# A change to a kernel

A Trainium2 kernel in raw Bass. Each change is traced through the code before it is run; then its result is given, and at the end why.

## The inputs

The reference program's inputs, by name, type and shape:

~~~text
L0_attn_a_x: float32 [8, 256, 128]
L0_attn_a_in_proj_w: float32 [512, 128]
L0_attn_a_in_proj_b: float32 [512]
L0_attn_a_conv_w: float32 [256, 1, 4]
L0_attn_a_conv_b: float32 [256]
L0_attn_a_x_proj_w: float32 [40, 256]
L0_attn_a_dt_proj_w: float32 [256, 8]
L0_attn_a_dt_proj_b: float32 [256]
L0_attn_a_A_log: float32 [256, 16]
L0_attn_a_D_param: float32 [256]
L0_attn_a_out_proj_w: float32 [128, 256]
L0_attn_a_out_proj_b: float32 [128]
L0_attn_b_W: float32 [384, 128]
L0_attn_b_b: float32 [384]
L0_ffn_w_qr: float32 [4, 128]
L0_ffn_w_kvr: float32 [4, 128]
L0_ffn_w_q: float32 [4, 512, 128]
L0_ffn_w_kv: float32 [4, 1024, 128]
L0_ffn_w_out: float32 [4, 128, 512]
L0_ffn_null_kv: float32 [2, 4, 8, 1, 64]
L0_ffn_null_token: float32 [1, 1, 128]
L1_attn_a_W_qk: float32 [128, 128]
L1_attn_a_W_v: float32 [128, 128]
L1_attn_a_alibi_slope: float32 [1]
L1_attn_b_w_attn: float32 [384, 128]
L1_attn_b_w_proj: float32 [128, 128]
L1_ffn_W_r: float32 [128, 128]
L1_ffn_W_k: float32 [128, 128]
L1_ffn_W_v: float32 [128, 128]
L1_ffn_mu_r: float32 [128]
L1_ffn_mu_k: float32 [128]
L2_attn_a_Wq: float32 [128, 128]
L2_attn_a_bq: float32 [128]
L2_attn_a_Wk: float32 [128, 128]
L2_attn_a_bk: float32 [128]
L2_attn_a_Wv: float32 [128, 128]
L2_attn_a_bv: float32 [128]
L2_attn_a_Wo: float32 [128, 128]
L2_attn_a_bo: float32 [128]
L2_attn_a_R: float32 [8, 8]
L2_attn_b_Wq: float32 [128, 128]
L2_attn_b_bq: float32 [128]
L2_attn_b_Wk: float32 [128, 128]
L2_attn_b_bk: float32 [128]
L2_ffn_router_w: float32 [128, 8]
L2_ffn_router_b: float32 [8]
L2_ffn_w1: float32 [8, 128, 512]
L2_ffn_b1: float32 [8, 512]
L2_ffn_w2: float32 [8, 512, 128]
L2_ffn_b2: float32 [8, 128]
L2_ffn_ow1: float32 [128, 512]
L2_ffn_ob1: float32 [512]
L2_ffn_ow2: float32 [512, 128]
L2_ffn_ob2: float32 [128]
L3_attn_a_Wq: float32 [1024, 128]
L3_attn_a_bq: float32 [1024]
L3_attn_a_Wk: float32 [1024, 128]
L3_attn_a_bk: float32 [1024]
L3_attn_a_Wv: float32 [1024, 128]
L3_attn_a_bv: float32 [1024]
L3_attn_a_Wo: float32 [128, 1024]
L3_attn_a_bo: float32 [128]
L3_attn_b_Wq: float32 [128, 128]
L3_attn_b_Wk: float32 [128, 128]
L3_attn_b_Wv: float32 [128, 128]
L3_attn_b_Wo: float32 [128, 128]
L3_ffn_in_proj_w: float32 [4, 384, 128]
L3_ffn_in_proj_b: float32 [4, 384]
L3_ffn_out_proj_w: float32 [4, 128, 128]
L3_ffn_out_proj_b: float32 [4, 128]
L3_ffn_ln1_w: float32 [4, 128]
L3_ffn_ln1_b: float32 [4, 128]
L3_ffn_lin1_w: float32 [4, 512, 128]
L3_ffn_lin1_b: float32 [4, 512]
L3_ffn_lin2_w: float32 [4, 128, 512]
L3_ffn_lin2_b: float32 [4, 128]
L3_ffn_ln2_w: float32 [4, 128]
L3_ffn_ln2_b: float32 [4, 128]
L3_ffn_gate_w: float32 [4, 128]
L3_ffn_gate_b: float32 [4]
~~~

## The kernel

This version passes the check below. Parts that the changes do not touch are left out, as marked.

~~~python
from contextlib import ExitStack
import concourse.bass as bass
import numpy as np
from concourse import mybir
F32 = mybir.dt.float32
BF16 = mybir.dt.bfloat16
ALU = mybir.AluOpType
ACT = mybir.ActivationFunctionType
AX_X = mybir.AxisListType.X
P = 128
B, T, D = 8, 256, 128
TT = T // P
# ... lines 13 to 26 left out
    def sem(self, name):
        s = self.nc.alloc_semaphore(f"{self.name}_{name}")
        self.sems.append(s)
        return s
# ... lines 31 to 37 left out
class Steps:
    def __init__(self, eng, sem):
        self.eng, self.sem, self.n = eng, sem, 0
# ... lines 41 to 43 left out
    def wait(self):
        self.eng.wait_ge(self.sem, self.n)
# ... lines 46 to 48 left out
    def restart(self):
        self.wait()
        self.eng.sem_clear(self.sem)
        self.n = 0
def layer_norm_stage(nc, g, name, big=None, have=0):
    first = TT * have
    groups = [range(t, min(t + 4, NT)) for t in range(first, NT, 4)]
    with Stage(nc, name) as st:
# ... lines 57 to 64 left out
        with nc.Block() as block:
# ... lines 66 to 75 left out
            def _(dve):
                for c in range(len(groups) + 1):
                    if c < len(groups):
                        for t in groups[c]:
                            dve.bn_stats(stats[:, t, :], g.x[:, t, :]).then_inc(stats_done, 1)
                        for t in groups[c]:
                            dve.wait_ge(stats_done, t - first + 1)
# ... lines 83 to 89 left out
            def _(pool):
# ... lines 91 to 93 left out
                for c, group in enumerate(groups):
                    tiles = slice(group[0], group[-1] + 1)
                    pool.wait_ge(aggr_done, group[-1] - first + 1)
# ... lines 97 to 101 left out
            def _(pe):
                for t in range(NT):
                    if t >= first:
                        pe.wait_ge(h_done, t - first + 1)
# ... lines 106 to 128 left out
class SlotPlan:
    H, HD, HP, NC = 16, 8, 4, 4
    KEYS = {None: ((0, 256), (0, 256)), "causal": ((0, 128), (0, 256)), "window": ((0, 128), (64, 256))}
    MASKED = {"causal": ((0, 128), (128, 256)), "window": ((0, 128), (64, 256))}
    QUERIES = {None: ((0, 256), (0, 256)), "causal": ((0, 256), (128, 256)), "window": ((0, 192), (128, 256))}
    def __init__(self, units, early, late, extra, mask=None, first=(), maxima=True):
        self.units, self.U, self.mask = units, units * self.NC, mask
        self.lag = 1 if mask is None else 2
        self.steps = range(-1, self.U + extra)
        self.tables = early, late
# ... lines 139 to 145 stand in the diff
            if maxima and u + 1 < self.U:
                order.append(("m", u + 1))
            order += self.late(u)
        self.number = {item: n for n, item in enumerate(order)}
    def items(self, u, table):
        unit, c = divmod(u, self.NC)
        return [(what, unit + rel) for what, rel in table.get(c, ()) if 0 <= unit + rel < self.units
                and (rel <= 0 or unit >= 0)]
    def early(self, u):
        return self.items(u, self.tables[0])
    def late(self, u):
        return self.items(u, self.tables[1])
    def at(self, kt):
        return slice(kt * self.n[0], kt * self.n[0] + self.n[kt])
    def pair(self, first, p):
        n = 2 * ((first + p) % 3)
        return slice(n, n + 2)
    def scores_at(self, u, p):
        return self.pair(4 * u - 2, p)
    def turned_at(self, u, p):
        return self.pair(4 * u + 4, p)
    def turns(self, u, c):
        r = u // self.NC + 2
        return r if 0 <= u < self.U and u % self.NC == c and r < self.units else None
    def behind(self, u, c, rel):
        r = u // self.NC - rel
        return r if u % self.NC == c and 0 <= r < self.units else None
    def ends(self, j):
        return j // self.NC if 0 <= j < self.U and j % self.NC == self.NC - 1 else None
class SlotSems:
    def __init__(self, st):
        self.zeroed = st.sem("zeroed")
        self.v_zeroed = st.sem("v_zeroed")
        self.qk_first = [st.sem(f"qk_first{c}") for c in range(4)]
        self.cut = st.sem("cut")
        self.x_mm = st.sem("x_mm")
        self.x_used = st.sem("x_used")
        self.stored = st.sem("stored")
        self.qk_in = st.sem("qk_in")
        self.scored = st.sem("scored")
# ... lines 186 to 195 left out
class BatchNorms:
    def __init__(self, st, first=0, name="ln"):
        self.first = first
# ... lines 199 to 207 left out
    def moments_dve(self, dve, g, r):
        n = r - self.first
        if n >= 2:
            dve.wait_ge(self.h_ready, n - 1)
        for t in range(TT):
            dve.bn_stats(self.stats[:, n % 2, t, :], g.x[:, TT * r + t, :]).then_inc(self.stats_done, 1)
        for t in range(TT):
            dve.wait_ge(self.stats_done, TT * n + t + 1)
            ins = dve.bn_aggr(self.mv[:, n % 2, t, :], self.stats[:, n % 2, t, :])
        ins.then_inc(self.var_ready, 1)
    def power_pool(self, pool, g, r):
        n = r - self.first
# ... lines 220 to 225 left out
    def apply_dve(self, dve, g, r):
        n = r - self.first
        dve.wait_ge(self.rstd_ready, n + 1)
        for t in range(TT):
            ins = dve.tensor_scalar(g.h[:, TT * r + t, :], g.x[:, TT * r + t, :], self.mv[:, n % 2, t, 0:1],
                                    self.rstd[:, n % 2, t:t + 1], ALU.subtract, ALU.mult)
        ins.then_inc(self.h_ready, 1)
    def rest_dve(self, dve, g):
        for r in range(self.first, min(self.first + 2, B)):
            self.moments_dve(dve, g, r)
        for r in range(self.first, B):
            self.apply_dve(dve, g, r)
            if r + 2 < B:
                self.moments_dve(dve, g, r + 2)
    def turn_pe(self, pe, g, r, to):
        if r >= self.first:
            pe.wait_ge(self.h_ready, r - self.first + 1)
# ... lines 243 to 247 left out
        self.qk = st.sb("qk", [P, 2, 2, a.NC, T])
# ... lines 249 to 261 left out
def slot_setup_pool(pool, a, b):
    pool.memset(b.negm[:], 0.0).then_inc(b.sems.zeroed, 1)
    pool.memset(b.qk[:, 1, 0, :, :], 0.0).then_inc(b.sems.zeroed, 1)
def slot_setup_act(act, g, a, b):
    for n in range(2):
        act.activation(b.qk[:, n, 1, :, :].rearrange("p c (t k) -> p (c t) k", t=TT),
                       g.ones[:].unsqueeze(1).to_broadcast([P, a.NC * TT, P]), ACT.Copy, scale=g.w("slot_one"))\
           .then_inc(b.sems.zeroed, 1)
def slot_setup_q_dve(dve, a, b):
    dve.memset(b.qk[:, 0, 0, :, :], 0.0).then_inc(b.sems.zeroed, 1)
def slot_setup_v_dve(dve, a, b):
    s = b.sems
    dve.memset(b.v[:], 0.0).then_inc(s.v_zeroed, 1)
    dve.wait_ge(s.v_zeroed, 1)
    dve.memset(b.v[:, :, :, :, a.HD:a.HD + 1], 1.0).then_inc(s.zeroed, 1)
def slot_wait_qk(eng, s, r, c):
    if r == 0:
        eng.wait_ge(s.qk_first[c], 64)
    elif c == 0:
        eng.wait_ge(s.qk_in, 64 * r)
def slot_store_sp(sp, a, b, scratch, r):
    s = b.sems
    sp.wait_ge(s.x_used, a.number[("qk", r)] + 1)
    if r == 0:
        sp.wait_ge(s.zeroed, 6)
        for c in range(a.NC):
            for h in range(a.HP):
                rows = 32 * c + a.HD * h
                sp.dma_start(b.qk[32 * h:32 * h + a.HD, 0, :, c, :], b.pk[rows:rows + a.HD, 0, :, :])\
                  .then_inc(s.qk_first[c], 16)
        return
    if r >= 3:
        slot_wait_qk(sp, s, r - 2, 0)
    sp.dma_start(scratch[r % 2], b.pk[:, r % 2, :, :].rearrange("p n t -> p (n t)")).then_inc(s.stored, 16)
    sp.wait_ge(s.stored, 16 * r)
    if r >= 2:
        sp.wait_ge(s.st_mm, 2 * a.NC * (r - 1))
    of = scratch[r % 2].rearrange("(c h e) (n t) -> h e n c t", c=a.NC, h=a.HP, n=2)
    for h in range(a.HP):
        sp.dma_start(b.qk[32 * h:32 * h + a.HD, r % 2, :, :, :], of[h]).then_inc(s.qk_in, 16)
def slot_x_pe(pe, a, b, item):
    n = a.number[item]
    if n:
        pe.wait_ge(b.sems.x_used, n)
def slot_front_pe(pe, a, b, h, item, wq, wk, wv):
# ... lines 307 to 313 left out
    last.then_inc(b.sems.x_mm, 1)
def slot_front_act(act, a, b, item, bq, bk, scale):
    s = b.sems
    what, r = item
    act.wait_ge(s.x_mm, a.number[item] + 1)
    if what == "qk":
        if r == 2:
            for c in range(a.NC):
                slot_wait_qk(act, s, 0, c)
        elif r >= 3:
            act.wait_ge(s.stored, 16 * (r - 2))
        act.activation(b.pk[:, r % 2, 0, :], b.X[:, 0:T], ACT.Identity, bias=bq, scale=scale)
        act.activation(b.pk[:, r % 2, 1, :], b.X[:, T:2 * T], ACT.Identity, bias=bk).then_inc(s.x_used, 1)
    else:
        if r == 0:
            act.wait_ge(s.zeroed, 6)
        act.activation(b.v[:, r % 2, :, :, 0:a.HD], b.X[:, 0:T].rearrange("p (t h e) -> p t h e", t=TT, h=a.H),
                       ACT.Copy).then_inc(s.x_used, 1)
def slot_scores_pe(pe, g, a, b, u):
    s = b.sems
    r, c = divmod(u, a.NC)
    slot_wait_qk(pe, s, r, c)
# ... lines 336 to 339 left out
    S = [b.R[:, a.scores_at(u, h // 2), :][:, h % 2, :] for h in range(a.HP)]
    for t in range(TT):
        lo, hi = a.keys[t]
        for h in range(a.HP):
            rows = slice(32 * h, 32 * (h + 1))
            last = pe.matmul(S[h][:, t * T:t * T + hi - lo], b.qk[rows, r % 2, 0, c, t * P:(t + 1) * P],
                             b.qk[rows, r % 2, 1, c, lo:hi], start=(t == 0), stop=(a.mask is None and t == TT - 1),
                             skip_group_check=True, tile_position=(32 * h, 0))
            if a.mask is None and t == TT - 1 and h % 2:
                last.then_inc(s.scored, 1)
    if a.mask is not None:
        for h in range(a.HP):
            for t in range(TT):
                lo, hi = a.masked[t]
                at = t * T + lo - a.keys[t][0]
                last = pe.matmul(S[h][:, at:at + hi - lo], g.ident_bf[:], g.masks[a.mask][:, t, lo:hi],
                                 start=False, stop=(t == TT - 1), skip_group_check=True)
            if h % 2:
                last.then_inc(s.scored, 1)
def slot_turned_scores_pe(pe, a, b, u):
    s = b.sems
    r, c = divmod(u, a.NC)
    pe.wait_ge(s.x_used, a.number[("m", u)] + 1)
# ... lines 363 to 375 left out
def slot_pv_pe(pe, a, b, j):
    s = b.sems
    r, c = divmod(j, a.NC)
    if c == 0:
        pe.wait_ge(s.x_used, a.number[("v", r)] + 1)
    pe.wait_ge(s.expd if a.mask is None else s.masked, 2 * (j + 1))
# ... lines 382 to 390 left out
def slot_turn_max_pe(pe, g, a, b, u):
# ... lines 392 to 396 left out
    last.then_inc(s.x_mm, 1)
# ... lines 398 to 403 left out
def slot_turn_o_pe(pe, g, a, b, item):
# ... lines 405 to 409 left out
    last.then_inc(b.sems.x_mm, 1)
def slot_project_pe(pe, a, b, item, wo):
# ... lines 412 to 414 left out
    last.then_inc(b.sems.x_mm, 1)
# ... lines 416 to 423 left out
def slot_cut_pool(pool, a, b, u):
    s = b.sems
    for p in range(2):
# ... lines 427 to 430 left out
        if a.mask == "window":
# ... lines 432 to 438 left out
def slot_max_dve(dve, a, b, u, p):
    s = b.sems
    dve.wait_ge(s.scored, 2 * u + p + 1)
    S = b.R[:, a.scores_at(u, p), :]
    at = slice(64 * p + a.HD, 64 * p + a.HD + 33, 32)
    if a.mask is None:
# ... lines 445 to 452 left out
def slot_add_max_dve(dve, a, b, u):
    s = b.sems
    r, c = divmod(u, a.NC)
    dve.wait_ge(s.x_mm, a.number[("m", u)] + 1)
    dve.tensor_tensor(b.qA[:, u % 2, :], b.qk[:, r % 2, 0, c, :], b.X[:, 0:T], ALU.add).then_inc(s.x_used, 1)
def slot_norm_dve(dve, a, b, j):
# ... lines 459 to 462 left out
    dve.reciprocal(b.rden[:, j % 2, :, :], tk[:, :, :, a.HD]).then_inc(s.recip, 1)
    dve.wait_ge(s.recip, j + 1)
    dve.tensor_tensor(b.o[:, r % 2, :, 32 * c:32 * (c + 1)].rearrange("p t (h e) -> p t h e", h=a.HP),
                      tk[:, :, :, 0:a.HD],
                      b.rden[:, j % 2, :, :].unsqueeze(3).to_broadcast([P, TT, a.HP, a.HD]), ALU.mult)\
       .then_inc(s.o_norm, 1)
def slot_attention_stage(nc, g, name, W, scale, mask=None, project=False, have=0, leave=0):
# ... lines 470 to 476 stand in the diff
    with Stage(nc, name) as st:
        b = SlotBuffers(st, a)
        s = b.sems
        ln = BatchNorms(st, have)
        nx = BatchNorms(st, 0, "next")
        bqs = st.sb("bqs", [P, 1])
# ... lines 483 to 487 left out
        with nc.Block() as block:
# ... lines 489 to 493 left out
            def _(pool):
                for r in range(have, 2):
                    ln.power_pool(pool, g, r)
                slot_setup_pool(pool, a, b)
                for u in range(U + 2):
                    if u < U and mask is not None:
                        slot_cut_pool(pool, a, b, u)
                    if (r := a.turns(u, 1)) is not None and r >= have:
                        ln.power_pool(pool, g, r)
# ... lines 503 to 509 left out
                    if (r := a.behind(u, *POWER)) is not None and r < leave:
                        nx.power_pool(pool, g, r)
            @block.tensor
            def _(pe):
                def other(item):
                    if item[0] == "h":
                        slot_x_pe(pe, a, b, item)
                        ln.turn_pe(pe, g, item[1], b.X).then_inc(s.x_mm, 1)
                    elif item[0] in ("qk", "v"):
                        slot_front_pe(pe, a, b, hT[item[1]], item, wq, wk, wv)
                    elif item[0] == "t":
# ... lines 521 to 523 left out
                for item in a.first:
                    other(item)
                pe.wait_ge(s.zeroed, 6)
                for u in a.steps:
# ... lines 528 to 531 left out
                    for item in a.early(u):
# ... lines 533 to 539 left out
                    for item in a.late(u):
                        other(item)
            @block.scalar
            def _(act):
                def other(item):
                    if item[0] == "t":
                        act.wait_ge(s.x_mm, a.number[item] + 1)
                        act.activation(b.oT[:], b.X[:, 0:T], ACT.Copy).then_inc(s.x_used, 1)
                    elif item[0] == "h":
                        act.wait_ge(s.x_mm, a.number[item] + 1)
                        act.activation(hT[item[1]], b.X[:, 0:T], ACT.Copy).then_inc(s.x_used, 1)
                    elif item[0] != "y":
# ... lines 552 to 557 left out
                for item in a.first:
                    other(item)
                for u in a.steps:
                    if 0 <= u - a.lag < U:
                        slot_out_act(act, a, b, u - a.lag)
                    for item in a.early(u):
                        other(item)
                    if 0 <= u < U:
                        slot_exp_act(act, a, b, u, 0)
                        slot_exp_act(act, a, b, u, 1)
                    for item in a.late(u):
# ... lines 569 to 580 stand in the diff
                            slot_max_dve(dve, a, b, u + 1, p)
                    for item in a.early(u):
                        if item[0] == "y":
                            r = item[1]
                            dve.wait_ge(s.x_mm, a.number[item] + 1)
                            xb = g.x[:, TT * r:TT * r + TT, :]
                            dve.tensor_tensor(xb, xb, b.X[:, 0:T].rearrange("p (t d) -> p t d", t=TT), ALU.add)\
                               .then_inc(s.x_used, 1)
# ... lines 589 to 591 left out
                    if 0 <= j < U:
                        r, c = divmod(j, NC)
                        if c == 0 and r >= 2:
                            if project:
                                dve.wait_ge(s.x_mm, a.number[("t", r - 2)] + 1)
# ... lines 597 to 599 left out
                    if (r := a.turns(u, 1)) is not None and r >= have:
                        ln.moments_dve(dve, g, r)
                    if (r := a.turns(u, 2)) is not None and r >= have:
                        ln.apply_dve(dve, g, r)
                    if (r := a.behind(u, *MOMENTS)) is not None and r < leave:
                        if project:
                            dve.wait_ge(s.x_used, a.number[("y", r)] + 1)
                        else:
                            dve.wait_ge(x_done, r + 1)
                        nx.moments_dve(dve, g, r)
                    if (r := a.behind(u, *APPLY)) is not None and r < leave:
# ... lines 611 to 622 stand in the diff
        self.pk = st.sb("pk", [P, 2, 2 * T])
        self.ex = st.sb("ex", [P, 2 * T])
        self.v = st.sb("v", [P, 2, TT, a.H, 32])
        self.sT = st.sb("sT", [P, a.lag + 1, a.HP, TT * a.n[0]])
        self.oc = st.sb("oc", [P, 2, T])
        self.rden = st.sb("rden", [P, 2, TT, a.HP])
        self.o = st.sb("o", [P, 2, TT, D])
        self.oT = st.sb("oT", [P, T])
        self.S = st.ps("S", [P, a.HP, 512])
        self.X = st.ps("X", [P, 512])
# ... lines 633 to 642 stand in the diff
        b = LinearBuffers(st, a)
        s = b.sems
        ln = BatchNorms(st, have)
        nx = BatchNorms(st, 0, "next")
        wq, wk, wv, wo = (g.w("L1b_" + n) for n in ("wq", "wk", "wv", "wo"))
        hT = [g.hT[:, r * T:(r + 1) * T] for r in range(B)]
        def diagonal(t, p):
            return t[:, 2 * p:2 * p + 2, :].rearrange("p h (k q) -> p (h k) q", k=TT)[:, :, 0:P]
        with nc.Block() as block:
            @block.sync
            def _(sp):
                for r in range(B):
                    sp.wait_ge(s.phi, r + 1)
                    if r == 0:
                        sp.wait_ge(s.zeroed, 3)
                        for c in range(NC):
                            for h in range(HP):
                                rows = 32 * c + a.HD * h
                                sp.dma_start(b.qk[32 * h:32 * h + a.HD, 0, :, c, :],
                                             b.pk[rows:rows + a.HD, 0, :].rearrange("p (n t) -> p n t", n=2))\
# ... lines 663 to 689 stand in the diff
            @block.tensor
            def _(pe):
                def other(item):
                    if item[0] == "h":
                        slot_x_pe(pe, a, b, item)
                        ln.turn_pe(pe, g, item[1], b.X).then_inc(s.x_mm, 1)
                    elif item[0] in ("qk", "v"):
                        slot_front_pe(pe, a, b, hT[item[1]], item, wq, wk, wv)
                    elif item[0] == "t":
                        slot_turn_o_pe(pe, g, a, b, item)
                    else:
# ... lines 701 to 707 stand in the diff
                    for kt in range(TT):
                        lo, hi = a.queries[kt]
                        for h in range(HP):
                            rows = slice(32 * h, 32 * (h + 1))
                            last = pe.matmul(b.S[:, h, a.at(kt)],
                                             b.qk[rows, r % 2, 1, c, kt * P:(kt + 1) * P], b.qk[rows, r % 2, 0, c, lo:hi],
                                             start=True, stop=True, skip_group_check=True, tile_position=(32 * h, 0))
                            if kt == TT - 1 and h % 2:
                                last.then_inc(s.scored, 1)
                def values(j):
                    r, c = divmod(j, NC)
                    if c == 0:
                        pe.wait_ge(s.x_used, a.number[("v", r)] + 1)
                    pe.wait_ge(s.low_masked, j + 1)
# ... lines 722 to 738 left out
                for item in a.first:
                    other(item)
                for u in a.steps:
# ... lines 742 to 744 left out
                    for item in a.early(u):
# ... lines 746 to 750 left out
                    for item in a.late(u):
                        other(item)
            @block.scalar
            def _(act):
                def other(item):
                    what, r = item
                    if what == "y":
                        return
                    act.wait_ge(s.x_mm, a.number[item] + 1)
                    if what == "qk":
                        if r:
# ... lines 762 to 768 stand in the diff
                        act.activation(b.pk[:, r % 2, :], b.X[:], ACT.Relu).then_inc(s.x_used, 1)
                    elif what == "v":
                        if r == 0:
                            act.wait_ge(s.zeroed, 3)
                        act.activation(b.v[:, r % 2, :, :, 0:a.HD],
                                       b.X[:, 0:T].rearrange("p (t h e) -> p t h e", t=TT, h=a.H), ACT.Copy)\
                           .then_inc(s.x_used, 1)
                    else:
                        to = b.oT[:] if what == "t" else hT[r]
                        act.activation(to, b.X[:, 0:T], ACT.Copy).then_inc(s.x_used, 1)
                for item in a.first:
                    other(item)
                for u in a.steps:
# ... lines 782 to 785 left out
                    for item in a.early(u):
                        other(item)
                    if 0 <= u < U:
                        act.wait_ge(s.scored, 2 * u + 2)
                        act.activation(b.sT[:, u % (a.lag + 1), 2:4, 0:a.width], b.S[:, 2:4, 0:a.width],
                                       ACT.Copy).then_inc(s.high_copied, 1)
                    for item in a.late(u):
                        other(item)
            @block.vector
            def _(dve):
                def phi(r):
                    dve.wait_ge(s.bent, r + 1)
                    dve.wait_ge(s.x_used, a.number[("qk", r)] + 1)
                    dve.scalar_tensor_tensor(out=b.pk[:, r % 2, :], in0=b.ex[:], scalar=1.0, in1=b.pk[:, r % 2, :],
                                             op0=ALU.min, op1=ALU.add).then_inc(s.phi, 1)
                def mask_low(u):
                    dve.wait_ge(s.scored, 2 * u + 1)
# ... lines 803 to 807 left out
                    ins.then_inc(s.low_masked, 1)
                def norm(j):
# ... lines 810 to 812 left out
                    dve.tensor_scalar(b.rden[:, j % 2, :, :], tk[:, :, :, a.HD], 1e-6, None, ALU.add).then_inc(s.den, 1)
                    dve.wait_ge(s.den, j + 1)
                    dve.reciprocal(b.rden[:, j % 2, :, :], b.rden[:, j % 2, :, :]).then_inc(s.recip, 1)
                    dve.wait_ge(s.recip, j + 1)
                    if c == 0 and r >= 2:
                        dve.wait_ge(s.x_mm, a.number[("t", r - 2)] + 1)
                    dve.tensor_tensor(b.o[:, r % 2, :, 32 * c:32 * (c + 1)].rearrange("p t (h e) -> p t h e", h=HP),
# ... lines 820 to 832 stand in the diff
                            dve.wait_ge(s.x_mm, a.number[("y", r)] + 1)
                            xb = g.x[:, TT * r:TT * r + TT, :]
                            dve.tensor_tensor(xb, xb, b.X[:, 0:T].rearrange("p (t d) -> p t d", t=TT), ALU.add)\
                               .then_inc(s.x_used, 1)
                    if 0 <= u < U:
                        mask_low(u)
                    if 0 <= u - a.lag < U:
                        norm(u - a.lag)
# ... lines 841 to 850 stand in the diff
                    if (r := a.behind(u, 2, 2)) is not None and r < leave:
                        nx.apply_dve(dve, g, r)
def encoder_stage(nc, g, name, have=0, leave=0):
    E, UNITS, NF = 4, 2 * B, 4
    early = {0: [("qk", 1)], 1: [("f1", -2)], 2: [("y", -1)], 3: [("f3", -2)]}
    late = {0: [("t1", -2)], 1: [("t", -1)], 2: [("f2", -2)], 3: [("v", 1)]}
    a = SlotPlan(UNITS, early, late, 14)
    U, NC = a.U, a.NC
    scale = a.HD ** -0.5
    scratch = nc.dram_tensor(f"{name}_scratch", (2, P, 2 * T), F32).ap()
    with Stage(nc, name) as st:
# ... lines 862 to 872 left out
        ln = BatchNorms(st, have)
# ... lines 874 to 914 left out
        with nc.Block() as block:
            @block.sync
            def _(sp):
# ... lines 918 to 931 left out
                for r in range(UNITS):
# ... lines 933 to 937 left out
                    if r + 2 < UNITS:
                        sp.wait_ge(s.x_mm, max(a.number[("v", r)], a.number[("qk", r)]) + 1)
                        sp.wait_ge(s.x_used, a.number[("qk", r)] + 1)
                        load(r + 2, "a")
            @block.gpsimd
            def _(pool):
                for r in range(have, min(have + 2, B)):
                    ln.power_pool(pool, g, r)
                slot_setup_pool(pool, a, b)
                for r in range(have + 2, B):
                    ln.power_pool(pool, g, r)
# ... lines 949 to 987 left out
            def _(pe):
                def other(item):
# ... lines 990 to 995 left out
                    elif what == "t":
                        slot_turn_o_pe(pe, g, a, b, item)
                    elif what == "y":
                        pe.wait_ge(b_in[r % 3], 16 * (r // 3 + 1))
                        slot_project_pe(pe, a, b, item, part(r, "wo"))
                    else:
# ... lines 1002 to 1006 left out
                        elif what in ("f1", "f2"):
# ... lines 1008 to 1017 left out
                        last.then_inc(s.x_mm, 1)
                for r in range(B):
                    if r >= 4:
                        pe.wait_ge(summed, r - 3)
                    ln.turn_pe(pe, g, r, b.R[:, r % 4, 0:T]).then_inc(turned, 1)
# ... lines 1023 to 1033 left out
                pe.wait_ge(s.zeroed, 6)
                for u in a.steps:
# ... lines 1036 to 1039 left out
                    for item in a.early(u):
# ... lines 1041 to 1047 left out
                    for item in a.late(u):
                        other(item)
            @block.scalar
            def _(act):
                def other(item):
# ... lines 1053 to 1060 left out
                    elif what in ("t", "t1", "f1", "f2"):
                        act.wait_ge(s.x_mm, a.number[item] + 1)
                        if what == "t":
                            act.wait_ge(b_in[r % 3], 16 * (r // 3 + 1))
                            act.activation(b.oT[:], b.X[:, 0:T], ACT.Identity, bias=part(r, "bv")).then_inc(s.x_used, 1)
                        elif what == "t1":
                            act.activation(x1T[:], b.X[:, 0:T], ACT.Copy).then_inc(s.x_used, 1)
                        else:
# ... lines 1069 to 1072 left out
                            ins.then_inc(s.x_used, 1)
# ... lines 1074 to 1093 left out
            def _(dve):
# ... lines 1095 to 1098 left out
                def pick(k):
                    of = masked if k else lg
# ... lines 1101 to 1131 left out
                def moments(n, of, stated):
                    for t in range(TT):
                        dve.bn_stats(stats[:, n, t, :], of[:, t, :]).then_inc(stats_done, 1)
# ... lines 1135 to 1139 left out
                for u in a.steps:
# ... lines 1141 to 1143 left out
                    for item in a.early(u):
                        what, r = item
                        if what == "y":
                            dve.wait_ge(hob_ready, r + 1)
                            dve.wait_ge(s.x_mm, a.number[item] + 1)
# ... lines 1149 to 1151 left out
                            dve.sem_inc(s.x_used, 1)
                        elif what == "f3":
# ... lines 1154 to 1156 left out
                            dve.wait_ge(s.x_mm, a.number[item] + 1)
# ... lines 1158 to 1160 left out
                            dve.sem_inc(s.x_used, 1)
# ... lines 1162 to 1165 left out
                    if (r := at_step(u, 3, -1)) is not None:
                        dve.wait_ge(rstd_ready, powers)
                        if r:
                            dve.wait_ge(x1b_ready, r)
                            dve.wait_ge(s.x_mm, a.number[("t1", r - 1)] + 1)
# ... lines 1171 to 1198 left out
def wide_attention_stage(nc, g, name, leave=0):
    H, HD = 16, 64
    NC = H * HD // P
    U = B * NC
# ... lines 1203 to 1211 left out
    with Stage(nc, name) as st:
# ... lines 1213 to 1222 left out
        S = st.ps("S", [P, 2, 2, 512])
# ... lines 1224 to 1226 left out
        (bias, bo_added, x_mm, x_used, scored, maxed, expd, recip, normed, turned, prT_cp, pv, oT_cp) = [
            st.sem(n) for n in ("bias", "bo_added", "x_mm", "x_used", "scored", "maxed", "expd", "recip", "normed",
# ... lines 1229 to 1232 left out
        with nc.Block() as block:
# ... lines 1234 to 1245 left out
            def _(pe):
                def use_bank(item):
                    n = number[item]
                    if n:
                        pe.wait_ge(x_used, n)
                for u in steps:
                    if 0 <= u < U:
                        pe.wait_ge(x_used, number[("qk", u)] + 1)
# ... lines 1254 to 1261 left out
                        last.then_inc(scored, 1)
                    w = u + FRONT
                    if w < U:
# ... lines 1265 to 1269 left out
                        last.then_inc(x_mm, 1)
# ... lines 1271 to 1281 left out
                    if w < U:
# ... lines 1283 to 1287 left out
                        last.then_inc(x_mm, 1)
                    j = u - PV
                    if 0 <= j < U:
                        pe.wait_ge(x_used, number[("v", j)] + 1)
# ... lines 1292 to 1300 left out
                    for item in projected(u):
# ... lines 1302 to 1310 left out
                        last.then_inc(x_mm, 1)
            @block.scalar
            def _(act):
                act.activation(bqs[:], bq, ACT.Copy, scale=scale).then_inc(bias, 1)
                for u in steps:
# ... lines 1316 to 1325 left out
                    if w < U:
                        act.wait_ge(x_mm, number[("v", w)] + 1)
                        act.activation(v[:, w % 6, :, :], X[:, 0:T].rearrange("p (t n) -> p t n", t=TT), ACT.Copy)\
                           .then_inc(x_used, 1)
# ... lines 1330 to 1337 left out
            def _(dve):
                dve.wait_ge(bias, 1)
                for u in steps:
# ... lines 1341 to 1344 left out
                    if 0 <= u < U:
                        dve.wait_ge(scored, u + 1)
# ... lines 1347 to 1349 left out
                    if w < U:
                        c = w % NC
                        dve.wait_ge(x_mm, number[("qk", w)] + 1)
                        dve.tensor_scalar(qT[:, w % 2, :], X[:, 0:T], scale, bqs[:, c:c + 1], ALU.mult, ALU.add)
                        dve.tensor_scalar(kT[:, w % 2, :], X[:, T:2 * T], bk[:, c:c + 1], None, ALU.add)\
                           .then_inc(x_used, 1)
# ... lines 1356 to 1359 left out
                    for item in projected(u):
# ... lines 1361 to 1363 left out
                        dve.wait_ge(x_mm, number[item] + 1)
                        xb = g.x[:, TT * b:TT * b + TT, :]
                        dve.tensor_tensor(xb, xb, X[:, 0:T].rearrange("p (t d) -> p t d", t=TT), ALU.add)\
                           .then_inc(x_used, 1)
                    if u in left:
                        r = left[u]
                        dve.wait_ge(x_used, number[("y", NC * r + NC - 1)] + 1)
# ... lines 1371 to 1450 left out
def kernel_attention_stage(nc, g, name):
    C = 512
    H, HD = 16, 8
    inv = HD ** -0.5
    with Stage(nc, name) as st:
        qk = st.sb("qk", [P, 2, NTOK])
# ... lines 1457 to 1614 left out
def moe_stage(nc, g, name, big=None, have=0):
# ... lines 1616 to 1623 left out
    with Stage(nc, name) as st:
# ... lines 1625 to 1642 left out
        with Stage(nc, name + "r") as sr:
            ln = BatchNorms(sr, have)
# ... lines 1645 to 1650 left out
            with nc.Block() as block:
# ... lines 1652 to 1673 left out
                def _(pe):
                    for r in range(B + 1):
                        if r < B:
                            if r >= 4:
                                pe.wait_ge(hT_cp, r - 3)
                            ln.turn_pe(pe, g, r, HT[:, r % 4, :]).then_inc(turned, 1)
# ... lines 1680 to 1725 left out
        with Stage(nc, name + "e") as se:
            H = se.ps("H", [P, 2, C])
# ... lines 1728 to 1730 left out
            (scattered, rows_in, tr_mm, tr_cp, h_mm, h_act, h_dve, o_mm, o_added, y_mm, y_cp, yr_mm, yr_cp,
             stored) = [se.sem(n) for n in (
# ... lines 1733 to 1741 left out
            def wait_piece(eng, p):
                n = number[p]
                eng.wait_ge(h_dve if by_dve[n] else h_act, sum(x == by_dve[n] for x in by_dve[:n + 1]))
            blocks = [(0, 4), (4, 8), (8, NBLK)]
            last_expert = [(hi * P - 1) // CAP for lo, hi in blocks]
            with nc.Block() as block:
                @block.gpsimd
                def _(pool):
# ... lines 1750 to 1754 left out
                    pool.wait_ge(stored, 16 * len(blocks))
# ... lines 1756 to 1760 left out
                def _(sp):
                    sp.wait_ge(scattered, 16 * NT)
                    sp.dma_start(rows[:], sent.rearrange("(k p) d -> p k d", p=P)).then_inc(rows_in, 16)
                    for n, (lo, hi) in enumerate(blocks):
                        sp.wait_ge(yr_cp, n + 1)
                        sp.dma_start(returned[lo * P:hi * P, :].rearrange("(k p) d -> p k d", p=P), rows[:, lo:hi, :])\
                          .then_inc(stored, 16)
# ... lines 1768 to 1919 left out
        S = st.ps("S", [P, 2, 512])
# ... lines 1921 to 2032 left out
def mamba_stage(nc, g, name):
# ... lines 2034 to 2036 left out
    N = STATE
    ROWS = 80
    ax, az = g.w("m_in_w"), g.w("m_in_b")
    with Stage(nc, name) as st:
# ... lines 2041 to 2176 left out
        with Stage(nc, name + "s") as ss:
# ... lines 2178 to 2198 left out
            with nc.Block() as block:
                @block.tensor
                def _(pe):
# ... lines 2202 to 2219 left out
                    for q in range(Q + 2):
# ... lines 2221 to 2231 left out
                        if j >= 0:
                            first, last_ = j % N == 0, j % N == N - 1
# ... lines 2234 to 2372 left out
def routed_attention_stage(nc, g, name, big=None, have=0, leave=0):
    plan = RoutedPlan()
    U, NB, G, H, DH, NQ, NK = plan.UNITS, plan.NB, plan.G, 8, 64, 128, 64
    ROWS = B * 2 * G
    wq, wk, wv, wo = g.big("r_wq"), g.big("r_wk"), g.big("r_wv"), g.big("r_wo")
    with Stage(nc, name) as st:
# ... lines 2379 to 2383 left out
        with Stage(nc, name + "r") as sr:
            ln = BatchNorms(sr, have)
# ... lines 2386 to 2390 left out
            mask = sr.sb("mask", [ROWS, T])
# ... lines 2392 to 2510 left out
            S = sa.ps("S", [P, 2, 512])
# ... lines 2512 to 2793 left out
        self.masks = {m: sb(f"mask_{m}", [P, TT, T], BF16) for m in ("causal", "window")}
# ... lines 2795 to 2802 left out
def load_stage(nc, g):
    with Stage(nc, "load") as st:
        x_in, zero, made, w_in = st.sem("x_in"), st.sem("zero"), st.sem("made"), st.sem("w_in")
        with nc.Block() as block:
            @block.sync
            def _(sp):
                sp.dma_start(g.x[:], g.a["x"].rearrange("b (t p) d -> p (b t) d", p=P)).then_inc(x_in, 16)
                n, first = g.W.shape[1], g.first_columns
# ... lines 2811 to 2857 left out
LAYERS = ["L0_attn_a", "L0_ffn", "L0_attn_b", "L0_ffn", "L1_attn_a", "L1_ffn", "L1_attn_b", "L1_ffn",
          "L2_attn_a", "L2_ffn", "L2_attn_b", "L2_ffn", "L3_attn_a", "L3_ffn", "L3_attn_b", "L3_ffn"]
OWN_NORM = ("L1_attn_b", "L0_ffn", "L2_ffn", "L0_attn_b", "L2_attn_b", "L3_attn_b", "L3_ffn")
LEFT = {"L0_ffn": 6, "L0_attn_b": 7, "L1_attn_b": 7, "L2_attn_b": 7, "L3_attn_a": 7, "L3_ffn": 7, "L3_attn_b": 7}
def build_program(nc, weights, a, layers=range(16)):
    with ExitStack() as stack:
# ... lines 2864 to 2868 left out
        for n in layers:
# ... lines 2870 to 2877 left out
            have = LEFT.get(LAYERS[n - 1], 0) if n and n - 1 in layers else 0
# ... lines 2879 to 3054 left out
    for to, of in (("ob", "out_proj_b"), ("b2", "lin2_b"), ("n1w", "ln1_w"), ("n1b", "ln1_b"),
                   ("n2w", "ln2_w"), ("n2b", "ln2_b")):
# ... lines 3057 to 3072 left out
~~~

## The check

Each version is built for the chip and then run in the instruction-level simulator with its race detector on. The run must end, and the outputs must be finite and agree with the reference within bounds. A version can fail by a data race, a semaphore race, a deadlock, NaN or inf, wrong values, a read of memory that it has not written, or a refusal by the build. The simulator fills memory that was never written with NaN and refuses most reads of bytes that still belong to an earlier tile. The race detector takes semaphore waits and drains, with what follows from them, as order. Queue order serves between TensorE's matmuls and transposes, except in the row-tile case below; on another engine it does not order a compute instruction's write after an earlier compute instruction's read, whatever the distance. It also counts as data races, when nothing orders them, two engines on one PSUM bank and 32-partition quadrant, reads included; two matmuls from different row tiles of one tiling mode into one bank and quadrant; and two Pool instructions in which different Q7 cores both read or both write the same 16 partitions, the cores being counted from each operand's start partition. A wait on an engine's compute instruction covers its earlier compute instructions. Most reads of SBUF or PSUM bytes last written under another tensor's name are refused, padding included.

## Change 1, to the kernel above

~~~diff
--- before.py
+++ after.py
@@ -139,7 +139,7 @@
         self.keys, self.queries, self.masked = self.KEYS[mask], self.QUERIES[mask], self.MASKED.get(mask)
         self.n = [hi - lo for lo, hi in self.queries]
         self.width = sum(self.n)
-        self.first = list(first) + [("qk", 0), ("v", 0)]
+        self.first = list(first) if first else [("qk", 0), ("v", 0)]
         order = self.first[:]
         for u in self.steps:
             order += self.early(u)
@@ -470,7 +470,7 @@
     early, late = {0: [("qk", 1)], 1: [("v", 1)]}, {3: [("h", 2)]}
     if project:
         early[3], late[2] = [("y", -1)], [("t", -1)]
-    a = SlotPlan(B, early, late, 4, mask, [("h", 0), ("h", 1)])
+    a = SlotPlan(B, early, late, 4, mask, [("h", 0), ("qk", 0), ("v", 0), ("h", 1)])
     U, NC = a.U, a.NC
     MOMENTS, POWER, APPLY = ((0, 2), (0, 2), (2, 2)) if project else ((2, 1), (3, 1), (0, 2))
     scratch = nc.dram_tensor(f"{name}_scratch", (2, P, 2 * T), F32).ap()
@@ -569,12 +569,15 @@
                         other(item)
             @block.vector
             def _(dve):
-                for r in range(have, 2):
-                    ln.moments_dve(dve, g, r)
+                if have < 1:
+                    ln.moments_dve(dve, g, 0)
                 slot_setup_q_dve(dve, a, b)
-                for r in range(have, 2):
-                    ln.apply_dve(dve, g, r)
+                if have < 1:
+                    ln.apply_dve(dve, g, 0)
                 slot_setup_v_dve(dve, a, b)
+                if have < 2:
+                    ln.moments_dve(dve, g, 1)
+                    ln.apply_dve(dve, g, 1)
                 for u in a.steps:
                     if u + 1 < U:
                         for p in range(2):
@@ -611,12 +614,13 @@
                         nx.apply_dve(dve, g, r)
 class LinearSems:
     def __init__(self, st):
-        names = ("zeroed", "v_zeroed", "x_mm", "x_used", "bent", "phi", "stored", "qk_in", "scored", "low_masked",
+        names = ("zeroed", "v_zeroed", "x_mm", "x_used", "bent", "phi", "stored", "scored", "low_masked",
                  "high_copied", "high_masked", "pv", "oc_cp", "turned", "den", "recip", "o_norm")
-        (self.zeroed, self.v_zeroed, self.x_mm, self.x_used, self.bent, self.phi, self.stored, self.qk_in, self.scored,
+        (self.zeroed, self.v_zeroed, self.x_mm, self.x_used, self.bent, self.phi, self.stored, self.scored,
          self.low_masked, self.high_copied, self.high_masked, self.pv, self.oc_cp, self.turned, self.den, self.recip,
          self.o_norm) = [st.sem(n) for n in names]
         self.qk_first = [st.sem(f"qk_first{c}") for c in range(4)]
+        self.qk_in = [st.sem(f"qk_in{n}") for n in range(2)]
 class LinearBuffers:
     def __init__(self, st, a):
         self.qk = st.sb("qk", [P, 2, 2, a.NC, T])
@@ -633,10 +637,15 @@
         self.O = st.ps("O", [P, 512])
         self.TK = st.ps("TK", [P, 512])
         self.sems = LinearSems(st)
+def linear_wait_qk(eng, s, r, c):
+    if r == 0:
+        eng.wait_ge(s.qk_first[c], 64)
+    elif c == 0:
+        eng.wait_ge(s.qk_in[r % 2], 64 * ((r + 1) // 2))
 def linear_attention_stage(nc, g, name, have=0, leave=0):
     early = {2: [("t", -1)], 3: [("y", -1)]}
-    late = {0: [("qk", 1)], 1: [("v", 1)], 3: [("h", 2)]}
-    a = SlotPlan(B, early, late, 5, "causal", [("h", 0), ("h", 1)], maxima=False)
+    late = {0: [("v", 1)], 1: [("h", 2)], 2: [("qk", 2)]}
+    a = SlotPlan(B, early, late, 5, "causal", [("h", 0), ("qk", 0), ("v", 0), ("h", 1), ("qk", 1)], maxima=False)
     U, NC, HP = a.U, a.NC, a.HP
     scratch = nc.dram_tensor(f"{name}_scratch", (2, P, 2 * T), F32).ap()
     with Stage(nc, name) as st:
@@ -663,27 +672,27 @@
                                   .then_inc(s.qk_first[c], 16)
                         continue
                     if r >= 3:
-                        slot_wait_qk(sp, s, r - 2, 0)
+                        linear_wait_qk(sp, s, r - 2, 0)
                     sp.dma_start(scratch[r % 2], b.pk[:, r % 2, :]).then_inc(s.stored, 16)
                     sp.wait_ge(s.stored, 16 * r)
                     if r >= 2:
                         sp.wait_ge(s.scored, 2 * NC * (r - 1))
                     of = scratch[r % 2].rearrange("(c h e) (n t) -> h e n c t", c=NC, h=HP, n=2)
                     for h in range(HP):
-                        sp.dma_start(b.qk[32 * h:32 * h + a.HD, r % 2, :, :, :], of[h]).then_inc(s.qk_in, 16)
+                        sp.dma_start(b.qk[32 * h:32 * h + a.HD, r % 2, :, :, :], of[h]).then_inc(s.qk_in[r % 2], 16)
             @block.gpsimd
             def _(pool):
                 for r in range(have, 2):
                     ln.power_pool(pool, g, r)
                 pool.memset(b.qk[:, 1, :, :, :], 0.0).then_inc(s.zeroed, 1)
-                for u in range(U + 1):
-                    if u < U:
+                for u in range(-1, U + 1):
+                    if 0 <= u < U:
                         pool.wait_ge(s.high_copied, u + 1)
                         m = diagonal(b.sT[:, u % (a.lag + 1), :, :], 1)
                         pool.affine_select(out=m, in_=m, compare_op=ALU.is_ge, fill=0.0, base=0,
                                            pattern=[[0, 2 * TT], [1, P]], channel_multiplier=-1)\
                             .then_inc(s.high_masked, 1)
-                    if (r := a.turns(u, 1)) is not None and r >= have:
+                    if (r := a.behind(u, 3, -3)) is not None and r >= have:
                         ln.power_pool(pool, g, r)
                     if (r := a.behind(u, 0, 2)) is not None and r < leave:
                         nx.power_pool(pool, g, r)
@@ -701,7 +710,7 @@
                         slot_project_pe(pe, a, b, item, wo)
                 def scores(u):
                     r, c = divmod(u, NC)
-                    slot_wait_qk(pe, s, r, c)
+                    linear_wait_qk(pe, s, r, c)
                     if u >= 1:
                         pe.wait_ge(s.low_masked, u)
                         pe.wait_ge(s.high_copied, u)
@@ -762,7 +771,7 @@
                             act.wait_ge(s.phi, r)
                         if r == 2:
                             for c in range(NC):
-                                slot_wait_qk(act, s, 0, c)
+                                linear_wait_qk(act, s, 0, c)
                         elif r >= 3:
                             act.wait_ge(s.stored, 16 * (r - 2))
                         act.activation(b.ex[:], b.X[:], ACT.Exp).then_inc(s.bent, 1)
@@ -820,13 +829,18 @@
                                       tk[:, :, :, 0:a.HD],
                                       b.rden[:, j % 2, :, :].unsqueeze(3).to_broadcast([P, TT, HP, a.HD]), ALU.mult)\
                        .then_inc(s.o_norm, 1)
-                for r in range(have, 2):
-                    ln.moments_dve(dve, g, r)
+                if have < 1:
+                    ln.moments_dve(dve, g, 0)
                 dve.memset(b.qk[:, 0, :, :, :], 0.0).then_inc(s.zeroed, 1)
-                for r in range(have, 2):
-                    ln.apply_dve(dve, g, r)
+                if have < 1:
+                    ln.apply_dve(dve, g, 0)
                 slot_setup_v_dve(dve, a, b)
+                if have < 2:
+                    ln.moments_dve(dve, g, 1)
                 phi(0)
+                if have < 2:
+                    ln.apply_dve(dve, g, 1)
+                phi(1)
                 for u in a.steps:
                     for what, r in a.early(u):
                         if what == "y":
@@ -841,10 +855,10 @@
                     for what, r in a.late(u):
                         if what == "qk":
                             phi(r)
-                    if (r := a.turns(u, 1)) is not None and r >= have:
+                    if (r := a.behind(u, 0, -2)) is not None and r >= max(have, 2):
+                        ln.apply_dve(dve, g, r)
+                    if (r := a.behind(u, 3, -3)) is not None and r >= have:
                         ln.moments_dve(dve, g, r)
-                    if (r := a.turns(u, 2)) is not None and r >= have:
-                        ln.apply_dve(dve, g, r)
                     if (r := a.behind(u, 0, 2)) is not None and r < leave:
                         dve.wait_ge(s.x_used, a.number[("y", r)] + 1)
                         nx.moments_dve(dve, g, r)
~~~

### Trace

1. Hunks in order.
- `SlotPlan.first`: the caller's list replaces the appended qk0/v0; `number` shifts.
- Slot attention: `first` is h0, qk0, v0, h1.
- Slot DVE prologue: norm of unit 1 moves behind `slot_setup_v_dve`.
- `LinearSems`: `qk_in` becomes two semaphores.
- `linear_wait_qk` is added. Linear tables: `late` puts v(+1) at c=0, h(+2) at c=1, qk(+2) at c=2; `first` ends with h1, qk1.
- SP uses `qk_in[r % 2]`. Pool starts at u=-1, with power at `behind(u, 3, -3)`.
- PE and ACT use the new wait. The DVE prologue adds `phi(1)`; apply and moments move.

2. Are all items still numbered once? Linear has B=8, NC=4, U=32. The first items are h0=0, qk0=1, v0=2, h1=3, qk1=4. At u=-1 the unit is -1, so positive `rel` is excluded. Then come v1 at u=0, h2 at 1, qk2 at 2, v2 at 4, h3 at 5, t0 and qk3 at 6, y0 at 7. The last are v7 at 24, h7 at 21, qk7 at 22, t7 at 34 and y7 at 35, inside `range(-1, 37)`. Each appears once. The encoder passes no `first`, so it retains qk0, v0.

3. Can the linear prologue stop? DVE runs moments 0, memset, apply 0, v setup, moments 1, then `phi(0)`, which waits `bent` 1 and `x_used` 2. Those need only h0 and qk0. Pool's power(1) needs moments 1, which is ahead of `phi(0)`, and its memset then brings `zeroed` to 3 for v0. Apply 1 follows, then PE h1, qk1, ACT's wait `phi` 1, `bent` 2 and `phi(1)`. No cycle. With have=7 the prologue norm calls vanish and both `phi` calls stay; `qk1` reads a ready hT.

4. Slot stage: ACT's v0 waits `zeroed` 6. Pool supplies its part after power(1), whose moments 1 wait on nothing but `stats_done` from DVE itself. h1 follows v0 on PE and waits `h_ready` 2, reached after both DVE setups. This closes.

5. Do the moved norm calls pair? `behind(-1, 3, -3)` gives -1+3=2, so moments(2) and power(2) run at u=-1; its wait `h_ready` 1 is met by apply 0. Apply(2) is at u=0, h2 at u=1. Middle: moments(3) at u=3, apply(3) at u=4, h3 at u=5. Last: moments(7) at 19, apply(7) at 20, h7 at 21. Moments(n) waits for apply(n-2), so the two slots of mv are safe. The pool at u=3 waits only `high_copied` 4 before power(3), which apply(3) at u=4 needs. No circular wait.

6. `qk_in` by parity: r=1 gives `qk_in[1]` 64, r=2 `qk_in[0]` 64, r=3 `qk_in[1]` 128, r=7 `qk_in[1]` 256. The formula `64 * ((r + 1) // 2)` yields 64, 64, 128, 256. SP at r=3 waits for unit 1's 64 before reusing scratch[1], and at r=4 for unit 2's. Each increment set is thus complete before the next on that semaphore. The Trainium skill's DMA page warns that two DMAs in flight on one semaphore can fill each other's count; the split keeps units r and r+1 apart. The four DMAs inside one unit are awaited only at the full 64.

7. pk, ex and qk reuse: qk2 on ACT waits `phi` 2 (ex free) and all four `qk_first` at 64 (pk slot 0 read). qk3 waits `stored` 16, and SP waits each `stored` before the next. SP at r=2 waits `scored` 8, so scores 0 to 3 have read qk slot 0. These hold.

8. Who still reads `b.v[:, r % 2]` when v(+1) comes one step sooner? The tile is `[P, 2, TT, a.H, 32]`, two slots. Slot 0 holds unit 0 for values 0 to 3, then unit 2. ACT's branch is:
`if r == 0: act.wait_ge(s.zeroed, 3)` and then the activation into `b.v[:, r % 2, ...]`. For r=2 its only guard is `act.wait_ge(s.x_mm, a.number[item] + 1)`, met by the PE's v2 matmul. So the write is safe only if values(3) stands before v2 on PE.

9. Where does values(3) stand? The PE body lines calling `values` are left out. The printed ones carry a lag: "causal" gives `self.lag = 2`, DVE calls `norm(u - a.lag)`, and sT has `a.lag + 1` = 3 slots, one each for u, u-1 and u-2. That points to values(j) in step j+2, so values(3) is at u=5. Before the change v2 was in the late list of u=5, behind it. Now `late = {0: [("v", 1)], ...}` puts v2 in the late list of u=4, where only values(2) has been issued.

10. Could another wait order ACT's write against values(3)? PE for v2 at u=4 signals `x_mm`; ACT then overwrites v slot 0. On PE, values(3) takes the `x_used` wait only when c == 0, and here c=3. Its printed `low_masked` 4 comes from DVE mask_low(3). The next `x_used` wait, of h3, is in the late list of u=5. `scores(5)` waits `high_copied` 5, an ACT copy made before v2 in ACT's own step 4. `high_masked` of unit step 3 likewise descends from an earlier copy. Neither direction is ordered: ACT's write does not wait for `pv` of 3, and PE's read does not wait for the write. The same occurs at u=8 with v3 against values(7), and last at u=24 with v7 against values(23).

11. First unit and tail of that hazard: v1 at u=0 fills fresh slot 1, with no reader before values(4), so nothing shows there. The first bad pair is v2 against values(3). If values(3) ran late it would also multiply unit 0's scores by unit 2's values, giving wrong numbers; the detector sees the unordered pair first.

12. Weighing: prologue, norm, semaphore split and DMA reuse close on named waits. The v slot does not. The placement of values(3) is inferred from the lag in DVE and the sT depth, which is the remaining doubt. The forecast is a data race in SBUF on `b.v`, between ACT's copy of unit 2 and the PE's values matmul of step 3.

Verdict before the run: it fails with a data race (chance of passing: 12 in 100).

### Result

The version failed with a data race.

~~~text
RaceCondition: Single-core race (core 0)
WRITE(s6_v) without proper synchronization with prior op READ(s6_v) which is PE instruction #4473, but this WRITE is only synchronized with PE instructions through #4472.
Prior Instruction I-13567 :  PE Matmult wait:S[s6_oc_cp]>=3 out=[dt.float32@s6_O_set:[[512, 32], [1, 256]]] in=[dt.float32@s6_sT_set:[[6144, 128], [1, 256]], dt.float32@s6_v_set+384:[[2048, 128], [1, 32]]] start_tensor_calc=True stop_tensor_calc=False tile_size=(128, 32) tile_position=(0, 0) 
Current Instruction I-14433 : ACT Activation wait:S[s6_x_mm]>=9 out=[dt.float32@s6_v_set:[[2048, 128], [32, 32], [1, 8]]] in=[dt.float32@s6_X_set:[[512, 128], [1, 256]], 0, 1, 0] func=ActivationFunctionType.Copy  update:S[s6_x_used]++1
~~~

## Trying a fix

Steps 9 and 10 found it: #4473, waiting `oc_cp` 3, reads `s6_v` at 384 (slot 0, head 12) for values(3); ACT's write waits `x_mm` 9, item v2 numbered 8. Returning v(+1) to c=1, ahead of h(+2), restores `x_mm` as cover.

~~~diff
--- before.py
+++ after.py
@@ -645,5 +645,5 @@
 def linear_attention_stage(nc, g, name, have=0, leave=0):
     early = {2: [("t", -1)], 3: [("y", -1)]}
-    late = {0: [("v", 1)], 1: [("h", 2)], 2: [("qk", 2)]}
+    late = {1: [("v", 1), ("h", 2)], 2: [("qk", 2)]}
     a = SlotPlan(B, early, late, 5, "causal", [("h", 0), ("qk", 0), ("v", 0), ("h", 1), ("qk", 1)], maxima=False)
     U, NC, HP = a.U, a.NC, a.HP
~~~

PE should issue v2 at u=5 after values(3), so ACT's `x_mm` wait covers the read; v3 and v7 follow the same pattern. v1 at u=1 still precedes values(4). Numbers stay consistent because all engines use one table, and h(+2) still precedes qk(+2). No buffer or semaphore is added. The main doubts are the left-out PE order and a later fault in the moved qk or norm work that this race hid. Chance of passing: 88 in 100.

The patched version passed the check.

The run confirms that with v(+1) back at c=1 no race is left under the check; the patched version was not run on a chip. The patch cures the fault by order and adds no wait. It gives up the one-step-earlier v copy, while the earlier qk and norm work stays. A third slot in `b.v` could keep v at c=0, at a cost in space and with edits to left-out readers.

## Why change 1 failed

The deciding rule comes from the code and the check: a reuse of a slot by another engine must be ordered after its last reader, here by a wait on an increment that comes after that reader. A wait on a PE compute instruction covers that instruction and PE's earlier compute ones, not PE's later ones. Before the change, the table placed v(+1) at c=1, so v2 stood on PE behind values(3), the last reader of slot 0; at c=0 it stands ahead of that reader. The Trainium skill's architecture page calls unsynchronised access by two engines a real hazard, so a chip could multiply unit 0's scores by unit 2's values. The size of that error was not measured.

The trace in hindsight. The forecast of a data race was right, and by the real cause. Steps 8 to 10 decided it and hold. Step 9 inferred the place of values(3) from the lag and the three sT slots, since the PE lines that call `values` were left out; the message bears out that values(3) comes after the v2 matmul on PE, and the pass of the patched version agrees with it. The later pairs, v3 with values(7) up to v7 with values(23), follow from the same table. The failing run stopped at the first pair, and the patched version shows no race at any of them.

To carry over. When a table moves a producer one step earlier in a software pipeline, find the last reader of the slot that it overwrites, counting the lag, and check that a wait ahead of the overwriting write, directly or through other waits, counts an increment on that reader or, where the reader is a compute instruction, on a later compute instruction or drain of its engine.
